# A change to a kernel

A Trainium2 kernel in raw Bass. Each change is traced through the code before it is run; then its result is given, and at the end why.

## The inputs

From the reference program:

~~~python
kernel_name = 'mk_seq_preln_d1_jaxref_r8_3b5cac'
_drawn_inputs = setup_inputs
def setup_inputs(seed: int=0):
    np.random.seed(seed)
    _w = jnp.asarray
    def _L0_attn_setup():
        import jax, jax.numpy as jnp
        import numpy as np
        B, T, C, H = (2, 256, 128, 16)
        D = C // H
        def _alibi_slopes(n_heads):
            return 2.0 ** (-(8.0 / n_heads) * jnp.arange(1, n_heads + 1, dtype=jnp.float32))
        key = jax.random.key(seed)
        k1, k2, k3 = jax.random.split(key, 3)
        return {'x': jax.random.normal(k1, (B, T, C), dtype=jnp.float32), 'w_attn': jax.random.normal(k2, (C, 3 * C), dtype=jnp.float32) * 0.02, 'b_attn': jnp.zeros((3 * C,), dtype=jnp.float32), 'w_proj': jax.random.normal(k3, (C, C), dtype=jnp.float32) * 0.02, 'b_proj': jnp.zeros((C,), dtype=jnp.float32)}
    _L0_attn_in = _L0_attn_setup()
    def _L0_ffn_setup():
        import jax, jax.numpy as jnp
        import numpy as np
        TEMPERATURE = 0.5
        CAPACITY_FACTOR = 1.25
        TOP_K = 1
        key = jax.random.key(seed)
        ks = jax.random.split(key, 5)
        B, S, D, H, E = (4, 256, 128, 256, 8)
        s = 0.02
        return {'x': jax.random.normal(ks[0], (B, S, D), jnp.float32), 'gate_w': jax.random.normal(ks[1], (E, D), jnp.float32) * s, 'gate_b': jnp.zeros((E,), jnp.float32), 'rms_w': jnp.ones((E,), jnp.float32), 'w1': jax.random.normal(ks[2], (E, D, H), jnp.float32) * s, 'b1': jnp.zeros((E, H), jnp.float32), 'w2': jax.random.normal(ks[3], (E, H, D), jnp.float32) * s, 'b2': jnp.zeros((E, D), jnp.float32)}
    _L0_ffn_in = _L0_ffn_setup()
    _d = {'L0_attn_x': _L0_attn_in['x'], 'L0_attn_w_attn': _L0_attn_in['w_attn'], 'L0_attn_b_attn': _L0_attn_in['b_attn'], 'L0_attn_w_proj': _L0_attn_in['w_proj'], 'L0_attn_b_proj': _L0_attn_in['b_proj'], 'L0_ffn_gate_w': _L0_ffn_in['gate_w'], 'L0_ffn_gate_b': _L0_ffn_in['gate_b'], 'L0_ffn_rms_w': _L0_ffn_in['rms_w'], 'L0_ffn_w1': _L0_ffn_in['w1'], 'L0_ffn_b1': _L0_ffn_in['b1'], 'L0_ffn_w2': _L0_ffn_in['w2'], 'L0_ffn_b2': _L0_ffn_in['b2']}
    _x0 = _d['L0_attn_x']
    _d['L0_attn_x'] = jax.random.normal(jax.random.fold_in(jax.random.key(seed), 1), (4, 512, 128), dtype=_x0.dtype)
    del _x0
    return _d
def setup_inputs(seed=0):
    import zlib
    import numpy as np
    out = dict(_drawn_inputs(seed))
    spreads = {'L0_attn_b_attn': (0.0, 0.392),
     'L0_attn_b_proj': (0.0, 0.1),
     'L0_ffn_gate_b': (0.0, 0.8),
     'L0_ffn_rms_w': (1.0, 0.6),
     'L0_ffn_b1': (0.0, 0.1),
     'L0_ffn_b2': (0.0, 0.1)}
    factors = {'L0_attn_w_attn': 4.022, 'L0_ffn_gate_w': 8.0}
    for name, (base, spread) in spreads.items():
        noise = np.random.default_rng([zlib.crc32(name.encode()), seed]).standard_normal(out[name].shape)
        drawn = base * np.exp(spread * noise) if base else spread * noise
        out[name] = jnp.asarray(drawn.astype(out[name].dtype))
    for name, factor in factors.items():
        out[name] = (out[name] * factor).astype(out[name].dtype)
    return out
~~~

## The kernel

This version passes the check below. Parts that the changes do not touch are left out, as marked.

~~~python
from contextlib import ExitStack
from concourse import mybir
ALU = mybir.AluOpType
ACT = mybir.ActivationFunctionType
AX = mybir.AxisListType
F32 = mybir.dt.float32
F32R = mybir.dt.float32r
BF16 = mybir.dt.bfloat16
I32 = mybir.dt.int32
P = 128
QUADS = 4
QR = P // QUADS
TERMS = 3
MASKED = -3.0e38
MASKED_SCORE = -1.0e30
HALF = P // 2
EPS_LN = 1e-5
EPS_F32 = 1.1920929e-07
EPS_GATE = 1e-6
RSQRT_GUESS = 0x5F3759DF
V_BANKS, A_BANKS = 3, 3
KINDS = 3
ROW_D, ROW_Q, CONST_TERM = 16, 4, 3
ALIBI_D, MAX_D = 4, 6
MAX_ROWS = MAX_D * ROW_D + CONST_TERM
C_IDENT, C_MASK, C_KEY, C_QUERY, C_QUAD, C_CORNER = 0, 128, 640, 1152, 1156, 1160
PLACES = 16
EARLY_PLAN = {
    "max": (-1, 0, 2, 3, 4, 5, 6, 8, 9, 9, 11), "take_max": (12,),
    "exp": (4, 4, 5, 6, 8, 8, 9, 11, 12, 14), "pv": (11, 15), "pv_last": (0,),
}
FIRST_PLAN = {
    "max": (-1, -1, -1, -1, -1, -1, 0, 1, 2, 3, 4), "take_max": (6,),
    "exp": (0, 1, 2, 3, 4, 5, 6, 7, 9, 10), "pv": (9, 12), "pv_last": (0,),
}
LATER_PLAN = {
    "max": (-1, -1, 2, 3, 4, 5, 6, 7, 9, 10, 11), "take_max": (13,),
    "exp": (4, 5, 6, 7, 8, 9, 10, 10, 13, 15), "pv": (12, 15), "pv_last": (0,),
}
STAGES = {
    "y_low": (2, 14, 0), "y_high": (0, 4, 1), "y_norm": (0, 5, 1), "attention": (0, 7, 1),
    "z_norm": (0, 13, 1), "z": (0, 15, 1), "logits": (2, 4, 1), "route": (3, 4, 1), "gates": (3, 15, 1),
    "ffn": (1, 14, 2), "x_stats": (0, 15, -1), "x_norm": (1, 7, -1), "x": (1, 10, -1), "k": (1, 12, -1),
    "q": (1, 15, -1), "v": (1, 14, -1), "b2": (2, 15, 0),
}
AHEAD = ("x_stats", "x_norm", "x", "k", "q", "v")
SCALAR_STAGES = {
    "k_high": (1, 7, -1), "q_high": (1, 9, -1), "gates": (3, 6, 1),
}
TILES = (5, 1, 5, 5)
LAST_TILES = (2, 2, 4)
FFN1_AT = (1, 1, 2, 2, 4)
FFN2_AT = (4, 7, 9, 11, 14)
FFN_TAIL_AT, LOGITS_TAIL_AT = 4, 8
SPLIT_TILES, SPLIT_RING, FFN2_LAG = 14, 4, 3
def due(stages, b, s, k, batches):
    return [(name, b - behind) for name, (step, place, behind) in stages.items()
            if (s, k) == (step, place) and 0 <= b - behind < batches
            and not (name in AHEAD and b - behind == 1)]
def block_kernel(nc, x, w_attn, w_proj, w1, w2, columns, rows, consts, out):
    B, T, C = x.shape
    H = 16
    D = C // H
    NT = w2.shape[1]
    E = (columns.shape[1] - NT - 2) // 2
    TB = T // P
    SETS = H // QUADS
    KIND_UNITS = [[(0,), (1,), (2,), (3,)], [(0,), (1,), (2,), (3,)], [(0, 1), (2, 3)]]
    EXP_UNITS = [(kind, quads) for kind in range(KINDS) for quads in KIND_UNITS[kind]]
    KIND_END = [4, 8, 10]
    UNITS = len(EXP_UNITS)
    HB = 6
    Q_LOADS = 16 * TERMS
    K_LOADS = 16 * 2
    K_LOW_LOADS = 16
    assert C == P and T == 512 and D == 8 and NT == 16
    MAX_UNITS = [(3, (0,)), (2, (0,)), (3, (1,)), (2, (1,)), (1, (0, 1)), (3, (2,)), (2, (2,)),
                 (3, (3,)), (2, (3,)), (1, (2, 3)), (0, (0, 1, 2, 3))]
    KEY_BLOCKS = [[0], [1, 3], [2]]
    KIND_AT = [0, 512, 1024]
    PCOLS = 1280
    with ExitStack() as ctx:
        def sb(name, shape, dt=F32):
            return ctx.enter_context(nc.sbuf_tensor(name, shape, dt))
        def bank(name):
            return ctx.enter_context(nc.psum_tensor(name, [P, 512], F32))
        def sem(name):
            return ctx.enter_context(nc.semaphore(name))
        cst = sb("cst", [P, C_QUAD + QUADS])
        ident = cst[:, C_IDENT:C_IDENT + P]
        zeros = sb("zeros", [P, T])
        ident_bf = sb("ident_bf", [P, P], BF16)
        score_mask = sb("score_mask", [P, P], BF16)
        w_attn_sb = sb("w_attn_sb", [P, 3 * C])
# ... lines 95 to 98 left out
        w1_lo = sb("w1_lo", [P, NT * P], F32R)
        w2_sb = sb("w2_sb", [P, NT, C])
        cols_sb = sb("cols_sb", [P, 2 * E + NT + 2])
        gate_sb = cols_sb[:, 0:E]
        b2_cols = cols_sb[:, E:2 * E]
        b1_cols = cols_sb[:, 2 * E:2 * E + NT]
        bq = cols_sb[:, 2 * E + NT:2 * E + NT + 1]
        bk = cols_sb[:, 2 * E + NT + 1:2 * E + NT + 2]
        gate_parts = sb("gate_parts", [P, 2 * E], F32R)
        rows_sb = sb("rows_sb", [P, 2 * C + 2 * E])
        bv_rows = rows_sb[:, 0:C]
        b_proj_rows = rows_sb[:, C:2 * C]
        gate_b_rows = rows_sb[:, 2 * C:2 * C + E]
        rms_rows = rows_sb[:, 2 * C + E:2 * C + 2 * E]
        b2_sum = sb("b2_sum", [P, 1])
        x_in = sb("x_in", [P, TB, C])
        stats1 = sb("stats1", [P, TB, 6])
        mv1 = sb("mv1", [P, TB, 2])
        rstd1 = sb("rstd1", [P, TB])
        xn = sb("xn", [P, TB, C])
        xT_hi = sb("xT_hi", [P, T], F32R)
        xT_lo = sb("xT_lo", [P, T], F32R)
        q_full = sb("q_full", [P, T])
        k_full = sb("k_full", [P, T])
        q_hi = sb("q_hi", [P, T], F32R)
        q_lo = sb("q_lo", [P, T], F32R)
        k_hi = sb("k_hi", [P, T], F32R)
        k_lo = sb("k_lo", [P, T], F32R)
        q_stack = [sb(f"q_stack{i}", [P, SETS, T], F32R) for i in range(2)]
        k_stack = sb("k_stack", [P, SETS, QUADS, T], F32R)
        w2_hi = k_stack[:, 0, :, :].rearrange("p q t -> p (q t)")
# ... lines 130 to 165 left out
        v_ring = [bank(f"v_ring{i}") for i in range(V_BANKS)]
        a_ring = [bank(f"a_ring{i}") for i in range(A_BANKS)]
        pv_bank = bank("pv_bank")
        ffn_bank = bank("ffn_bank")
# ... lines 170 to 176 left out
        wa_loaded = sem("wa_loaded")
        rows_loaded = sem("rows_loaded")
        wp_loaded = sem("wp_loaded")
        w1_loaded = sem("w1_loaded")
        w2_loaded = sem("w2_loaded")
        xres_loaded = sem("xres_loaded")
        q_loaded = sem("q_loaded")
        first_q_loaded = sem("first_q_loaded")
        k_loaded = [[sem(f"k_loaded{half}{q}") for q in range(QUADS)] for half in range(2)]
        k_low_loaded = [[sem(f"k_low_loaded{half}{q}") for q in range(QUADS)] for half in range(2)]
        m_loaded = sem("m_loaded")
        stored = sem("stored")
        wa_split = sem("wa_split")
        w1_split = sem("w1_split")
        w2_split = sem("w2_split")
        hidden_split = sem("hidden_split")
        v_const = sem("v_const")
        zeros_set = sem("zeros_set")
        mask_ready = sem("mask_ready")
        q_const = sem("q_const")
        k_const = sem("k_const")
        v_filled = sem("v_filled")
        v_freed = sem("v_freed")
        e_filled = sem("e_filled")
        e_freed = sem("e_freed")
        g_filled = sem("g_filled")
        g_freed = sem("g_freed")
        dve_step = sem("dve_step")
        xn_ready = sem("xn_ready")
        xT_ready = sem("xT_ready")
        q_ready = sem("q_ready")
        k_ready = sem("k_ready")
        q_split = sem("q_split")
        k_split = sem("k_split")
        pool_step = sem("pool_step")
        v_ready = sem("v_ready")
# ... lines 213 to 237 left out
        def q_count(b):
            return Q_LOADS * (b + SETS - 2 if b else 0) + 16 * max(0, b - 2)
        def next_set(b, s):
            return (b, s + 1) if s < SETS - 1 else (b + 1, 0)
        def plan(n):
            return FIRST_PLAN if n == 0 else EARLY_PLAN if n <= SETS else LATER_PLAN
        def planned(b, s, k, what):
            return [unit for unit, place in enumerate(plan(SETS * b + s)[what]) if place == k]
        def maxima_due(n, k):
            units = []
            for ahead in (1, 2):
                for unit, place in enumerate(plan(n + ahead - 1)["max"]):
                    at = place if (n + ahead) % SETS else max(place, 0)
                    if at == k - PLACES * (ahead - 1) and n + ahead < SETS * B:
                        units.append(((n + ahead) // SETS, (n + ahead) % SETS, unit))
            return units
        def chunk(b, s):
            n = SETS * b + s - SETS - 1
            if n < 0:
                return 0, range(0)
            sizes = LAST_TILES if b == B - 1 and s > 0 else TILES
            first = sum(sizes[:n % SETS])
            return n // SETS, range(first, first + sizes[n % SETS])
        def send_k(queue, part, half, g, q, loaded):
            rows = QR * q + half * QR // 2
            queue.dma_start(k_stack[ROW_Q * q + g::ROW_D, 2 * half:2 * half + 2, q, :].bitcast(F32),
                            part[rows:rows + QR // 2, :].bitcast(F32)).then_inc(loaded, 16)
        def send_max(queue, row, part, b, s):
            queue.dma_start(q_stack[b % 2][row:row + ROW_D - CONST_TERM:ROW_Q, s, :].bitcast(F32),
                            part[:].bitcast(F32)).then_inc(m_loaded, 16)
        def send_q(queue, g, part, s, loaded):
            queue.dma_start(q_stack[0][g::ROW_Q, s, :].bitcast(F32), part[s::SETS, :].bitcast(F32)).then_inc(loaded, 16)
        def inverse_sqrt(engine, settle, y, src, scale, eps, v, t, fused=False):
            settle(engine.tensor_scalar(v, src, scale, eps, ALU.mult, ALU.add))
            settle(engine.tensor_scalar(y.bitcast(I32), v.bitcast(I32), -0.5, float(RSQRT_GUESS), ALU.mult, ALU.add))
# ... lines 273 to 284 left out
        def _(sp):
            def load_x(b):
                if b >= 1:
                    sp.wait_ge(xn_ready, b)
                sp.dma_start(x_in[:], x_view[b]).then_inc(x_loaded, 16)
            def load_x_next():
                sp.dma_start(x_next, x_view[1]).then_inc(x_next_loaded, 16)
            def load_residual(b):
                if b >= 1:
                    sp.wait_ge(xb_ready, b)
                sp.dma_start(x_res[:], x_view[b]).then_inc(xres_loaded, 16)
            def load_q(b):
# ... lines 297 to 300 left out
                if b == 1:
                    sp.wait_ge(q_const, SETS * (b + 1))
                for g, part in ((0, 0), (1, 0), (2, 1)):
                    sp.wait_ge(q_split, 2 * b + part + 1)
                    sp.dma_start(q_stack[b % 2][g::ROW_Q, :, :].bitcast(F32),
                                 (q_hi, q_lo)[part][:].bitcast(F32)).then_inc(q_loaded, 16)
            def load_rest_of_q(sets):
                sp.wait_ge(q_split, 2)
                for s in sets:
                    for g, part in ((0, q_hi), (1, q_hi), (2, q_lo)):
                        send_q(sp, g, part, s, q_loaded)
            def load_k(b, half, quads=range(QUADS)):
                if b == 0:
                    sp.wait_ge(k_const, QUADS * (half + 1))
                else:
                    sp.wait_ge(e_filled, UNITS * (SETS * (b - 1) + 2 * half + 2))
                sp.wait_ge(k_split, 2 * b + 1)
                for q in quads:
                    for g in (0, 2):
                        send_k(sp, k_hi, half, g, q, k_loaded[half][q])
            def load_max(b, s):
                sp.wait_ge(m_ready, SETS * b + s + 1)
                send_max(sp, MAX_ROWS, m_hi, b, s)
                if (b, s) != (0, 0):
                    send_max(sp, MAX_ROWS + ROW_D, m_lo, b, s)
            def store(b):
                sp.wait_ge(result_ready, b + 1)
                sp.dma_start(out_view[b], result[:]).then_inc(stored, 16)
            load_x(0)
            sp.dma_start(cst[:, C_KEY:], consts[:, C_KEY:C_CORNER]).then_inc(cst_loaded, 16)
            sp.dma_start(w_attn_sb[:], w_attn).then_inc(wa_loaded, 16)
            sp.dma_start(corner, consts[:, C_CORNER:]).then_inc(corner_loaded, 16)
            sp.dma_start(cst[:, C_MASK:C_KEY], consts[:, C_MASK:C_KEY]).then_inc(mask_loaded, 16)
            sp.dma_start(cols_sb[:], columns).then_inc(rows_loaded, 16)
            sp.dma_start(rows_sb[:], rows.to_broadcast([P, rows.shape[1]])).then_inc(rows_loaded, 16)
            load_x_next()
            sp.dma_start(w1_sb[:], w1).then_inc(w1_loaded, 16)
            load_k(0, 0, [0])
            sp.wait_ge(q_const, SETS)
            sp.wait_ge(q_split, 1)
            send_q(sp, 0, q_hi, 0, first_q_loaded)
            send_q(sp, 1, q_hi, 0, first_q_loaded)
            load_k(0, 0, [3])
            load_rest_of_q((1, 2))
            load_k(0, 1)
            load_max(0, 0)
            for b in range(B):
                for s in range(SETS):
                    if s == 0 and b >= 1:
                        load_k(b, 1)
                        load_residual(b)
                        if b + 1 < B:
                            load_x(b + 1)
                    if s == 1 and b >= 2:
                        store(b - 2)
                    if s == 2 and b + 1 < B:
                        load_k(b + 1, 0)
                        load_q(b + 1)
# ... lines 359 to 369 left out
        def _(pool):
            def split(src, hi, lo, done, step):
                pool.tensor_copy(hi, src).then_inc(done, 1)
                pool.wait_ge(done, step + 1)
                pool.tensor_tensor(lo, src, hi.bitcast(F32), ALU.subtract).then_inc(done, 1)
            def split_low(b, part):
                full, hi, lo, parts, loads, count = (
                    (k_full, k_hi, k_lo, k_split, k_low_loaded[0] + k_low_loaded[1], K_LOW_LOADS * b),
                    (q_full, q_hi, q_lo, q_split, [q_loaded], q_count(b)))[part]
                pool.wait_ge(parts, 2 * b + 1)
                if b >= 1:
                    for loaded in loads:
                        pool.wait_ge(loaded, count)
                pool.tensor_tensor(lo[:], full[:], hi[:].bitcast(F32), ALU.subtract).then_inc(parts, 1)
            def set_ones(tile, e):
                slots = tile[:].rearrange("p n (s e) q i -> p (n s) e q i", e=2)[:, :, e, :, :]
                pool.memset(slots[:, :, :, 16 + 8 * e:24 + 8 * e], 1.0).then_inc(v_const, 1)
            def load_k_low(b, half):
                if b == 0:
                    pool.wait_ge(k_const, QUADS * (half + 1))
                else:
                    pool.wait_ge(e_filled, UNITS * (SETS * (b - 1) + 2 * half + 2))
                pool.wait_ge(k_split, 2 * b + 2)
                for q in range(QUADS):
                    send_k(pool, k_lo, half, 1, q, k_low_loaded[half][q])
            steps = [0]
            def settle(ins):
                steps[0] += 1
                ins.then_inc(pool_step, 1)
                pool.wait_ge(pool_step, steps[0])
            def x_rstd(b):
                pool.wait_ge(x_stats_ready, b + 1)
                inverse_sqrt(pool, settle, rstd1[:], mv1[:, :, 1], 1.0, EPS_LN, var[:, 0, :], var[:, 1, :])
                pool.sem_inc(x_rstd_ready, 1)
            def z_rstd(b):
                pool.wait_ge(z_stats_ready, b + 1)
                inverse_sqrt(pool, settle, rstd2[:], mv2[:, :, 1], 1.0, EPS_LN, var[:, 0, :], var[:, 1, :])
                pool.sem_inc(z_rstd_ready, 1)
            def mask_probs(n):
                pool.wait_ge(e_freed, UNITS * n + KIND_END[0])
                triangle = probs[:, n % 2, :, 0:P]
                pool.affine_select(out=triangle, in_=triangle, compare_op=ALU.is_ge, fill=0.0, base=0,
                                   pattern=[[0, QUADS], [1, P]], channel_multiplier=-1).then_inc(probs_masked, 1)
            def norm_logits(b):
                pool.wait_ge(square_ready, b + 1)
                inverse_sqrt(pool, settle, inverse_rms[:], mean_square[:], 1.0 / E, EPS_F32, var[:, 0, :], var[:, 1, :])
                settle(pool.tensor_tensor(lg2[:], lg[:], inverse_rms[:].unsqueeze(2).to_broadcast([P, TB, E]), ALU.mult))
                pool.tensor_tensor(lg[:], lg2[:], rms_rows.unsqueeze(1).to_broadcast([P, TB, E]),
                                   ALU.mult).then_inc(logits_normed, 1)
            pool.memset(zeros[:], 0.0).then_inc(zeros_set, 1)
            pool.wait_ge(zeros_set, 1)
            pool.affine_select(out=ident, in_=zeros[:, 0:P], compare_op=ALU.not_equal, fill=1.0, base=0,
                               pattern=[[1, P]], channel_multiplier=-1).then_inc(ident_set, 1)
            pool.affine_select(out=ident_bf[:], in_=zeros[:, 0:P], compare_op=ALU.not_equal, fill=1.0, base=0,
                               pattern=[[1, P]], channel_multiplier=-1).then_inc(mask_ready, 1)
            pool.affine_select(out=score_mask[:], in_=zeros[:, 0:P], compare_op=ALU.is_ge, fill=MASKED_SCORE, base=0,
                               pattern=[[1, P]], channel_multiplier=-1).then_inc(mask_ready, 1)
            pool.wait_ge(xT_ready, 1)
            settle(pool.memset(v_ones[0][:], 0.0))
            for e in range(2):
                set_ones(v_ones[0], e)
            load_k_low(0, 0)
            load_k_low(0, 1)
            settle(pool.memset(v_ones[1][:], 0.0))
            for e in range(2):
                set_ones(v_ones[1], e)
            def residual(b):
                pool.wait_ge(xres_loaded, 16 * (b + 1))
                if b >= 1:
                    pool.wait_ge(x2_ready, b)
                pool.tensor_tensor(xb_res[:], x_res[:], b_proj_rows.unsqueeze(1).to_broadcast([P, TB, C]),
                                   ALU.add).then_inc(xb_ready, 1)
            for b in range(B):
                for s in range(SETS):
                    if b == 0 and s == 0:
                        pool.wait_ge(w1_loaded, 16)
                        split(w1_sb[:], w1_hi[:], w1_lo[:], w1_split, 0)
                        pool.wait_ge(rows_loaded, 32)
                        split(gate_sb, gate_parts[:, 0:E], gate_parts[:, E:2 * E], w1_split, 2)
                    if s == 0 and b >= 1:
# ... lines 450 to 469 left out
        def _(act):
            uses = [0]
            def a_bank():
                uses[0] += 1
                return a_ring[(uses[0] - 1) % A_BANKS]
# ... lines 475 to 484 left out
            def evacuate_pv(b, half):
                act.wait_ge(pv_done, SETS * b + 2 * half + 2)
                if b >= 1:
                    act.wait_ge(y_norm_ready, 2 * (b - 1) + half + 1)
                act.activation(y_raw[:, half, :], pv_bank[:], ACT.Copy).then_inc(pv_evacuated, 1)
            def gelu_tile(b, m):
                n = NT * b + m
                act.wait_ge(g_filled, n + 1)
                if b == 0 and m == 0:
                    act.wait_ge(rows_loaded, 32)
                    act.wait_ge(w1_split, 2)
                if n >= HB:
                    act.wait_ge(ffn2_done, n - HB + 1)
                act.activation(hidden[:, n % HB, :], a_bank()[:], ACT.Gelu,
                               bias=b1_cols[:, m:m + 1]).then_inc(g_freed, 1)
            def evacuate_ffn(b):
                act.wait_ge(ffn2_done, NT * (b + 1))
                if b == 0:
                    act.wait_ge(b2_ready, 1)
                else:
                    act.wait_ge(result_ready, b)
                act.activation(ffn_T[:], ffn_bank[:], ACT.Identity, bias=b2_sum[:, 0:1]).then_inc(ffn_evacuated, 1)
            def gate_exponentials(b):
                act.wait_ge(gate_in, b + 1)
                act.activation(lge[:], lg2[:], ACT.Exp, scale=2.0).then_inc(gate_exp, 1)
            def split_high(b, part):
                full, hi, ready, parts, loads, count = (
                    (k_full, k_hi, k_ready, k_split, k_loaded[0] + k_loaded[1], K_LOADS * b),
                    (q_full, q_hi, q_ready, q_split, [q_loaded], q_count(b)))[part]
                act.wait_ge(ready, b)
                if b >= 1:
                    for loaded in loads:
                        act.wait_ge(loaded, count)
                act.activation(hi[:], full[:], ACT.Copy).then_inc(parts, 1)
            def q_constants(i):
                for s in range(SETS):
                    act.activation(q_stack[i][:, s, :], corner, ACT.Identity,
                                   bias=cst[:, C_QUERY + s:C_QUERY + s + 1]).then_inc(q_const, 1)
            def k_constants(half, quads):
                for q in quads:
                    act.activation(k_stack[:, 2 * half:2 * half + 2, q, :],
                                   cst[:, C_KEY:C_KEY + T].unsqueeze(1).to_broadcast([P, 2, T]),
                                   ACT.Copy, scale=cst[:, C_QUAD + q:C_QUAD + q + 1]).then_inc(k_const, 1)
            act.wait_ge(zeros_set, 1)
            act.activation(lge[:], zeros[:, 0:TB * E].rearrange("p (n e) -> p n e", n=TB), ACT.Exp)
            act.wait_ge(cst_loaded, 16)
            k_constants(0, (0, 1))
            act.wait_ge(wa_loaded, 16)
            act.activation(w_attn_hi[:], w_attn_sb[:], ACT.Copy).then_inc(wa_split, 1)
            k_constants(0, (2, 3))
            act.wait_ge(corner_loaded, 16)
            q_constants(0)
            act.wait_ge(k_const, QUADS)
            act.wait_ge(k_split, 1)
            for q in (1, 2):
                for g in (0, 2):
                    send_k(act, k_hi, 0, g, q, k_loaded[0][q])
            act.wait_ge(q_const, SETS)
            act.wait_ge(q_split, 2)
            send_q(act, 2, q_lo, 0, first_q_loaded)
            k_constants(1, range(QUADS))
            q_constants(1)
            act.wait_ge(m_ready, 1)
            send_max(act, MAX_ROWS + ROW_D, m_lo, 0, 0)
            for b in range(B):
                for s in range(SETS):
                    if s == 1 and b >= 2:
                        evacuate_ffn(b - 2)
                    fb, tiles = chunk(b, s)
                    for i, m in enumerate(tiles):
                        if s == 0 and i == 2:
                            evacuate_pv(b - 1, 1)
                        gelu_tile(fb, m)
                    if s == 0 and b >= 1 and not tiles:
                        evacuate_pv(b - 1, 1)
                    if s == 2:
# ... lines 561 to 581 left out
        def _(pe):
            uses = [0]
            a_uses = []
            def v_bank():
                n = uses[0]
                uses[0] += 1
                if n >= V_BANKS:
                    pe.wait_ge(v_freed, n - V_BANKS + 1)
                return v_ring[n % V_BANKS]
            def a_bank(freed, count):
                n = len(a_uses)
                a_uses.append((freed, count))
                if n >= A_BANKS:
                    pe.wait_ge(*a_uses[n - A_BANKS])
                return a_ring[n % A_BANKS]
            def split_product(dst, lhs, rhs):
                pe.matmul(dst, lhs[0], rhs[0], start=True, stop=False)
                pe.matmul(dst, lhs[0], rhs[1], start=False, stop=False)
                return pe.matmul(dst, lhs[1], rhs[0], start=False, stop=True)
            def idle_products(count):
                for _ in range(count):
                    pe.matmul(ffn_bank[:], unused[:, 0, 0:P], unused[:, 0, :], start=True, stop=True)
            def transpose_x(b):
                pe.wait_ge(xn_ready, b + 1)
                if b == 0:
                    pe.wait_ge(ident_set, 1)
                dst = v_bank()
                for n in range(TB):
                    last = pe.transpose(dst[:, n * P:(n + 1) * P], xn[:, n, :], ident)
                last.then_inc(v_filled, 1)
            def project_qk(b, part):
                pe.wait_ge(xT_ready, b + 1)
                if b == 0:
                    pe.wait_ge(wa_split, 2)
                cols = slice(part * C, (part + 1) * C)
                dst = v_bank()
                split_product(dst[:], (w_attn_hi[:, cols], w_attn_lo[:, cols]),
                              (xT_hi[:], xT_lo[:])).then_inc(v_filled, 1)
            def project_v(b):
                cols = slice(2 * C, 3 * C)
                dst = v_bank()
                for n in range(TB):
                    tok = slice(n * P, (n + 1) * P)
                    last = split_product(dst[:, tok], (xT_hi[:, tok], xT_lo[:, tok]),
                                         (w_attn_hi[:, cols], w_attn_lo[:, cols]))
                last.then_inc(v_filled, 1)
            def max_unit(b, s, k):
                if k == 0 and b < 2 and s == 0:
                    pe.wait_ge(q_const, SETS * (b + 1))
                if k == 0 and b == 0 and s % 2 == 0:
                    pe.wait_ge(k_const, QUADS * (s // 2 + 1))
                if k == 0 and b == 0 and s == 0:
                    pe.wait_ge(first_q_loaded, Q_LOADS)
                elif k == 0 and b == 0 and s < SETS - 1:
                    pe.wait_ge(q_loaded, Q_LOADS * (SETS - 2))
                elif k == 0:
                    pe.wait_ge(q_loaded, q_count(b + 1))
                n, quads = MAX_UNITS[k]
                if n == TB - 1 and s % 2 == 0:
                    pe.wait_ge(k_loaded[s // 2][quads[0]], K_LOADS * (b + 1))
                    pe.wait_ge(k_low_loaded[s // 2][quads[0]], K_LOW_LOADS * (b + 1))
                cols = P * (n + 1)
                dst = v_bank()[:, 0:len(quads) * cols].rearrange("p (q t) -> p q t", t=cols)
                pe.matmul(dst, q_stack[b % 2][:, s, n * P:(n + 1) * P],
                          k_stack[:, s, quads[0]:quads[-1] + 1, 0:cols], start=True, stop=True).then_inc(v_filled, 1)
            def transpose_max(b, s):
                n = SETS * b + s
                pe.wait_ge(max_ready, n + 1)
                dst = v_bank()
                pe.transpose(dst[0:TB * QUADS, 0:P], row_max[:, n % 2, :], ident).then_inc(v_filled, 1)
            def exp_unit(b, s, k):
                n = SETS * b + s
                kind, quads = EXP_UNITS[k]
                if n == 0 and kind == 1:
                    pe.wait_ge(mask_ready, 2)
                if k == 0:
                    pe.wait_ge(m_loaded, 32 * (n + 1))
# ... lines 659 to 674 left out
                pe.matmul(diagonal, ident_bf[:], score_mask[:].unsqueeze(1).to_broadcast([P, blocks, P]),
                          start=False, stop=True, skip_group_check=True).then_inc(e_filled, 1)
            def pv(b, s, kind):
                n = SETS * b + s
                if kind == 0:
# ... lines 680 to 701 left out
            def transpose_y(b, half):
                pe.wait_ge(pv_evacuated, 2 * b + half + 1)
                dst = v_bank()
                for n in range(TB):
                    last = pe.transpose(dst[:, n * P:(n + 1) * P], y_raw[:, half, n * P:(n + 1) * P], ident)
                last.then_inc(v_filled, 1)
            def transpose_y_norm(b):
                pe.wait_ge(y_norm_ready, 2 * (b + 1))
                dst = v_bank()
                for n in range(TB):
                    last = pe.transpose(dst[:, n * P:(n + 1) * P], y_norm[:, n * P:(n + 1) * P], ident)
                last.then_inc(v_filled, 1)
            def project_y(b):
                pe.wait_ge(yT_ready, b + 1)
                if b == 0:
                    pe.wait_ge(wp_loaded, 16)
                dst = v_bank()
                for n in range(TB):
                    last = pe.matmul(dst[:, n * P:(n + 1) * P], yT[:, n * P:(n + 1) * P], w_proj_sb[:],
                                     start=True, stop=True)
                last.then_inc(v_filled, 1)
            def transpose_z(b):
                pe.wait_ge(z_ready, b + 1)
                dst = v_bank()
                for n in range(TB):
                    last = pe.transpose(dst[:, n * P:(n + 1) * P], z[:, n, :], ident)
                last.then_inc(v_filled, 1)
            def logits(b):
                pe.wait_ge(zT_ready, b + 1)
# ... lines 731 to 733 left out
                for n in range(TB):
# ... lines 735 to 737 left out
                    last = pe.matmul(sums, zT_lo[:, tok], gate_parts[:], start=False, stop=True)
                last.then_inc(v_filled, 1)
            def ffn1(b, m):
                n = NT * b + m
                if m == 0:
                    pe.wait_ge(zT_ready, b + 1)
                dst = a_bank(g_freed, n + 1)
                cols = slice(m * P, (m + 1) * P)
                split_product(dst[:], (w1_hi[:, cols], w1_lo[:, cols]), (zT_hi[:], zT_lo[:])).then_inc(g_filled, 1)
            def ffn2(b, m):
                n = NT * b + m
                pe.wait_ge(g_freed, n + 1)
                if b == 0 and m == 0:
                    pe.wait_ge(w2_loaded, 16)
                if b >= 1 and m == 0:
                    pe.wait_ge(ffn_evacuated, b)
                pe.matmul(ffn_bank[:], w2_sb[:, m, :], hidden[:, n % HB, :], start=(m == 0),
                          stop=(m == NT - 1)).then_inc(ffn2_done, 1)
# ... lines 756 to 769 left out
            def transpose_ffn(b):
                pe.wait_ge(ffn_evacuated, b + 1)
                dst = v_bank()
                for n in range(TB):
                    last = pe.transpose(dst[:, n * P:(n + 1) * P], ffn_T[:, n * P:(n + 1) * P], ident)
                last.then_inc(v_filled, 1)
            def side(b, s, k):
                for stage, of in due(STAGES, b, s, k, B):
# ... lines 778 to 793 left out
                    if stage == "q":
                        project_qk(of, 0)
                    if stage == "k":
                        project_qk(of, 1)
                    if stage == "v":
                        project_v(of)
                fb, tiles = chunk(b, s)
                for m, at in zip(tiles, FFN1_AT):
                    if k == at:
                        ffn1(fb, m)
                for m, at in zip(tiles, FFN2_AT):
                    if k == at:
                        ffn2(fb, m)
            pe.wait_ge(warm_set, 1)
            idle_products(18)
            transpose_x(0)
            idle_products(3)
            project_qk(0, 1)
            project_qk(0, 0)
            project_v(0)
            transpose_x(1)
            for k in range(len(MAX_UNITS)):
                max_unit(0, 0, k)
            transpose_max(0, 0)
            project_qk(1, 1)
            project_qk(1, 0)
            project_v(1)
            for k in range(PLACES):
                for unit in maxima_due(-1, k):
                    if unit[1] == 1:
                        max_unit(*unit)
            for b in range(B):
                for s in range(SETS):
                    n = SETS * b + s
                    for k in range(PLACES):
                        side(b, s, k)
                        for unit in maxima_due(SETS * b + s, k):
                            max_unit(*unit)
                        if planned(b, s, k, "take_max") and next_set(b, s)[0] < B:
                            transpose_max(*next_set(b, s))
                        for unit in planned(b, s, k, "exp"):
                            exp_unit(b, s, unit)
                        for kind in planned(b, s, k, "pv"):
                            pv(b, s, kind)
                        if planned(b, s, k, "pv_last") and n >= 1:
                            pv((n - 1) // SETS, (n - 1) % SETS, KINDS - 1)
            pv(B - 1, SETS - 1, KINDS - 1)
            tiles = range(sum(LAST_TILES), NT)
            for i, m in enumerate(tiles):
# ... lines 843 to 865 left out
        def _(dve):
            uses = [0]
            steps = [0]
            def v_bank():
                uses[0] += 1
                dve.wait_ge(v_filled, uses[0])
                return v_ring[(uses[0] - 1) % V_BANKS]
            def settle(ins):
                steps[0] += 1
                ins.then_inc(dve_step, 1)
                dve.wait_ge(dve_step, steps[0])
            def split(src, hi, lo, freed, ready):
                settle(dve.tensor_copy(hi, src))
                settle(dve.tensor_tensor(lo, src, hi.bitcast(F32), ALU.subtract))
                dve.sem_inc(freed, 1)
                dve.sem_inc(ready, 1)
            def statistics(src, stats, mv, ready):
                for n in range(TB):
                    ins = dve.bn_stats(stats[:, n, :], src[:, n, :])
                settle(ins)
                for n in range(TB):
                    ins = dve.bn_aggr(mv[:, n, :], stats[:, n, :])
                ins.then_inc(ready, 1)
            def normalise(src, mv, rstd, dst, ready):
                for n in range(TB):
                    ins = dve.tensor_scalar(dst[:, n, :], src[:, n, :], mv[:, n, 0:1], rstd[:, n:n + 1],
                                            ALU.subtract, ALU.mult)
                ins.then_inc(ready, 1)
            def take_x(b):
                if b == 1:
                    dve.wait_ge(x_next_loaded, 16)
                else:
                    dve.wait_ge(x_loaded, 16 * max(b, 1))
                if b >= 1:
                    dve.wait_ge(xn_ready, b)
                statistics(x_next if b == 1 else x_in, stats1, mv1, x_stats_ready)
            def root_x(b):
                dve.wait_ge(x_stats_ready, b + 1)
                inverse_sqrt(dve, settle, rstd1[:], mv1[:, :, 1], 1.0, EPS_LN, rt[:, 0, :], rt[:, 1, :], fused=True)
                dve.sem_inc(x_rstd_ready, 1)
            def root_z(b):
                dve.wait_ge(z_stats_ready, b + 1)
                inverse_sqrt(dve, settle, rstd2[:], mv2[:, :, 1], 1.0, EPS_LN, rt[:, 0, :], rt[:, 1, :], fused=True)
                dve.sem_inc(z_rstd_ready, 1)
            def normalise_x(b):
                dve.wait_ge(x_stats_ready, b + 1)
                dve.wait_ge(x_rstd_ready, b + 1)
                if b >= 1:
                    dve.wait_ge(xT_ready, b)
                normalise(x_next if b == 1 else x_in, mv1, rstd1, xn, xn_ready)
            def normalise_z(b):
                dve.wait_ge(z_stats_ready, b + 1)
                dve.wait_ge(z_rstd_ready, b + 1)
                normalise(x2[b % 2], mv2, rstd2, z, z_ready)
            def take_xT(b):
                bank_ = v_bank()
                split(bank_[:], xT_hi[:], xT_lo[:], v_freed, xT_ready)
            def take_q(b):
                bank_ = v_bank()
                dve.wait_ge(q_split, 2 * b)
                settle(dve.tensor_scalar(q_full[:], bank_[:], bq, float(D) ** -0.5, ALU.add, ALU.mult))
                dve.sem_inc(v_freed, 1)
                dve.sem_inc(q_ready, 1)
            def first_parts():
                dve.wait_ge(rows_loaded, 32)
                bank_ = v_bank()
                settle(dve.tensor_scalar(k_hi[:], bank_[:], bk, None, ALU.add))
                dve.sem_inc(k_split, 1)
                settle(dve.scalar_tensor_tensor(out=k_lo[:], in0=bank_[:], scalar=bk, in1=k_hi[:].bitcast(F32),
                                                op0=ALU.add, op1=ALU.subtract))
                dve.sem_inc(k_split, 1)
                dve.sem_inc(v_freed, 1)
                bank_ = v_bank()
                settle(dve.tensor_scalar(q_full[:], bank_[:], bq, float(D) ** -0.5, ALU.add, ALU.mult))
                dve.sem_inc(v_freed, 1)
                dve.tensor_copy(q_hi[:], q_full[:]).then_inc(q_split, 1)
                dve.wait_ge(q_split, 1)
                dve.tensor_tensor(q_lo[:], q_full[:], q_hi[:].bitcast(F32), ALU.subtract).then_inc(q_split, 1)
            def low_weights():
                dve.wait_ge(wa_split, 1)
                dve.tensor_tensor(w_attn_lo[:], w_attn_sb[:], w_attn_hi[:].bitcast(F32),
                                  ALU.subtract).then_inc(wa_split, 1)
            def take_k(b):
                bank_ = v_bank()
                dve.wait_ge(k_split, 2 * b)
                settle(dve.tensor_scalar(k_full[:], bank_[:], bk, None, ALU.add))
                dve.sem_inc(v_freed, 1)
                dve.sem_inc(k_ready, 1)
            def take_v(b):
                bank_ = v_bank()
                if b < 2:
                    dve.wait_ge(v_const, 2 * (b + 1))
                else:
                    dve.wait_ge(pv_done, SETS * (b - 1))
                for s in range(SETS):
                    at = 8 * (s % 2)
                    src = bank_[:].rearrange("p (n q s i) -> p n q s i", n=TB, q=QUADS, s=SETS)[:, :, :, s, :]
                    bias = bv_rows.rearrange("p (a q s i) -> p a q s i", a=1, q=QUADS, s=SETS)[:, :, :, s, :]
                    ins = dve.tensor_tensor(v_ones[b % 2][:, :, s, :, at:at + D], src,
                                            bias.to_broadcast([P, TB, QUADS, D]), ALU.add)
                settle(ins)
                dve.sem_inc(v_freed, 1)
                dve.sem_inc(v_ready, 1)
            def max_unit(b, s, k):
                n = SETS * b + s
                t, quads = MAX_UNITS[k]
                bank_ = v_bank()
                cols = P * (t + 1)
                for i, q in enumerate(quads):
                    at = i * cols
                    ins = dve.tensor_tensor_reduce(unused[:, (uses[0] - 1) % V_BANKS, at:at + cols],
                                                   bank_[:, at:at + cols],
                                                   cst[:, C_MASK + T - cols:C_MASK + T], 1.0, MASKED,
                                                   ALU.add, ALU.max,
                                                   row_max[:, n % 2, q * TB + t:q * TB + t + 1])
                ins.then_inc(v_freed, 1)
                if k == len(MAX_UNITS) - 1:
                    dve.wait_ge(v_freed, uses[0])
                    dve.sem_inc(max_ready, 1)
            def take_max(b, s):
                n = SETS * b + s
                bank_ = v_bank()
                if n >= 1:
                    dve.wait_ge(m_loaded, 32 * n)
                src = bank_[0:TB * QUADS, 0:P]
                settle(dve.tensor_scalar(m_hi[:], src, -1.0, None, ALU.mult))
                settle(dve.scalar_tensor_tensor(out=m_lo[:], in0=src, scalar=-1.0, in1=m_hi[:].bitcast(F32),
                                                op0=ALU.mult, op1=ALU.subtract))
                dve.sem_inc(v_freed, 1)
                dve.sem_inc(m_ready, 1)
# ... lines 996 to 1004 left out
            def take_yT(b):
                bank_ = v_bank()
                settle(dve.tensor_copy(yT[:], bank_[:]))
                dve.sem_inc(v_freed, 1)
                dve.sem_inc(yT_ready, 1)
            def take_attention(b):
                bank_ = v_bank()
                dve.wait_ge(xb_ready, b + 1)
                settle(dve.tensor_tensor(x2[b % 2][:], bank_[:].rearrange("p (n c) -> p n c", n=TB), xb_res[:], ALU.add))
                dve.sem_inc(v_freed, 1)
                dve.sem_inc(x2_ready, 1)
                statistics(x2[b % 2], stats2, mv2, z_stats_ready)
            def take_zT(b):
                bank_ = v_bank()
                if b >= 1:
                    dve.wait_ge(g_filled, NT * b)
                split(bank_[:], zT_hi[:], zT_lo[:], v_freed, zT_ready)
            def take_logits(b):
# ... lines 1023 to 1028 left out
                settle(dve.tensor_tensor(lg2[:], lg[:], lg[:], ALU.mult))
                dve.tensor_reduce(mean_square[:], lg2[:], AX.X, ALU.add).then_inc(square_ready, 1)
            def route(b):
                dve.wait_ge(logits_normed, b + 1)
                settle(dve.tensor_reduce(rt[:, 3, :], lg[:], AX.X, ALU.max))
                dve.tensor_tensor(lg2[:], lg[:], rt[:, 3, :].unsqueeze(2).to_broadcast([P, TB, E]),
                                  ALU.subtract).then_inc(gate_in, 1)
            def take_gates(b):
                dve.wait_ge(gate_exp, b + 1)
                settle(dve.tensor_reduce(rt[:, 0, :], lge[:], AX.X, ALU.add))
                settle(dve.reciprocal(rt[:, 1, :], rt[:, 0, :]))
                settle(dve.tensor_scalar(rt[:, 2, :], rt[:, 1, :], EPS_GATE, None, ALU.add))
                settle(dve.reciprocal(rt[:, 3, :], rt[:, 2, :]))
                settle(dve.tensor_tensor(gate[b % 2][:], rt[:, 1, :], rt[:, 3, :], ALU.mult))
# ... lines 1043 to 1063 left out
            def side(b, s, k):
                for stage, of in due(STAGES, b, s, k, B):
# ... lines 1066 to 1085 left out
                    if stage == "b2" and of == 0:
                        dve.tensor_reduce(b2_sum[:], b2_cols, AX.X, ALU.add).then_inc(b2_ready, 1)
                    if stage == "x_stats":
                        take_x(of)
                    if stage == "x_norm":
                        normalise_x(of)
                    if stage == "x":
                        take_xT(of)
                    if stage == "q":
                        take_q(of)
                    if stage == "k":
                        take_k(of)
                    if stage == "v":
                        take_v(of)
            dve.memset(unused[:, 0, :], 1.0).then_inc(warm_set, 1)
            take_x(0)
            root_x(0)
            normalise_x(0)
            low_weights()
            take_xT(0)
            take_x(1)
            first_parts()
            take_v(0)
            root_x(1)
            normalise_x(1)
            take_xT(1)
            dve.wait_ge(mask_loaded, 16)
            for k in range(len(MAX_UNITS)):
                max_unit(0, 0, k)
            take_max(0, 0)
            take_k(1)
            take_q(1)
            take_v(1)
            for k in range(PLACES):
                for unit in maxima_due(-1, k):
                    if unit[1] == 1:
                        max_unit(*unit)
            for b in range(B):
                for s in range(SETS):
                    for k in range(PLACES):
                        side(b, s, k)
                        for unit in maxima_due(SETS * b + s, k):
                            max_unit(*unit)
                        if planned(b, s, k, "take_max") and next_set(b, s)[0] < B:
                            take_max(*next_set(b, s))
            take_y(B - 1, 1)
            take_yT(B - 1)
            take_attention(B - 1)
# ... lines 1134 to 1145 left out
def constants(H, T):
    import numpy as np
    SETS = H // QUADS
# ... lines 1149 to 1166 left out
def qk_order(a):
    import numpy as np
    q, k, v = np.split(a.reshape(-1, 3 * P), 3, 1)
    q = q.reshape(-1, QUADS, 4, 8).transpose(0, 3, 1, 2)
    k = k.reshape(-1, QUADS, 2, 2, 8).swapaxes(-1, -2)
    return np.concatenate([q.reshape(-1, P), k.reshape(-1, P), v], 1).reshape(a.shape)
def kernel(**inputs):
# ... lines 1174 to 1178 left out
    E, C, F = w1.shape
# ... lines 1180 to 1194 left out
    args = [nc.dram_tensor(name, v.shape, mybir.dt.from_np(v.dtype), kind="ExternalInput").ap()
            for name, v in arrays.items()]
    args.append(nc.dram_tensor("out", x.shape, F32, kind="ExternalOutput").ap())
# ... lines 1198 to 1201 left out
~~~

## The check

Each version is built for the chip and then run in the instruction-level simulator with its race detector on. The run must end, and the outputs must be finite and agree with the reference within bounds. A version can fail by a data race, a semaphore race, a deadlock, NaN or inf, wrong values, a read of memory that it has not written, or a refusal by the build. The simulator fills memory that was never written with NaN and refuses most reads of bytes that still belong to an earlier tile.

## Change 1, to the kernel above

~~~diff
--- before.py
+++ after.py
@@ -30,8 +30,8 @@
     "exp": (4, 4, 5, 6, 8, 8, 9, 11, 12, 14), "pv": (11, 15), "pv_last": (0,),
 }
 FIRST_PLAN = {
-    "max": (-1, -1, -1, -1, -1, -1, 0, 1, 2, 3, 4), "take_max": (6,),
-    "exp": (0, 1, 2, 3, 4, 5, 6, 7, 9, 10), "pv": (9, 12), "pv_last": (0,),
+    "max": (-1, -1, -1, -1, 0, 1, 2, 3, 4, 5, 6), "take_max": (8,),
+    "exp": (0, 0, 1, 2, 3, 4, 5, 6, 7, 9), "pv": (9, 12), "pv_last": (0,),
 }
 LATER_PLAN = {
     "max": (-1, -1, 2, 3, 4, 5, 6, 7, 9, 10, 11), "take_max": (13,),
@@ -43,7 +43,7 @@
     "ffn": (1, 14, 2), "x_stats": (0, 15, -1), "x_norm": (1, 7, -1), "x": (1, 10, -1), "k": (1, 12, -1),
     "q": (1, 15, -1), "v": (1, 14, -1), "b2": (2, 15, 0),
 }
-AHEAD = ("x_stats", "x_norm", "x", "k", "q", "v")
+AHEAD = {"x_norm": (0, 9), "x": (0, 13), "k": (1, 2), "v": (1, 6), "q": (1, 9)}
 SCALAR_STAGES = {
     "k_high": (1, 7, -1), "q_high": (1, 9, -1), "gates": (3, 6, 1),
 }
@@ -55,8 +55,8 @@
 SPLIT_TILES, SPLIT_RING, FFN2_LAG = 14, 4, 3
 def due(stages, b, s, k, batches):
     return [(name, b - behind) for name, (step, place, behind) in stages.items()
-            if (s, k) == (step, place) and 0 <= b - behind < batches
-            and not (name in AHEAD and b - behind == 1)]
+            if 0 <= b - behind < batches and not (name == "x_stats" and b - behind == 1)
+            and (s, k) == (AHEAD.get(name, (step, place)) if b - behind == 1 else (step, place))]
 def block_kernel(nc, x, w_attn, w_proj, w1, w2, columns, rows, consts, out):
     B, T, C = x.shape
     H = 16
@@ -111,6 +111,7 @@
         gate_b_rows = rows_sb[:, 2 * C:2 * C + E]
         rms_rows = rows_sb[:, 2 * C + E:2 * C + 2 * E]
         b2_sum = sb("b2_sum", [P, 1])
+        bq_scaled = sb("bq_scaled", [P, 1])
         x_in = sb("x_in", [P, TB, C])
         stats1 = sb("stats1", [P, TB, 6])
         mv1 = sb("mv1", [P, TB, 2])
@@ -194,6 +195,7 @@
         zeros_set = sem("zeros_set")
         mask_ready = sem("mask_ready")
         q_const = sem("q_const")
+        bias_scaled = sem("bias_scaled")
         k_const = sem("k_const")
         v_filled = sem("v_filled")
         v_freed = sem("v_freed")
@@ -340,6 +342,8 @@
             sp.wait_ge(q_split, 1)
             send_q(sp, 0, q_hi, 0, first_q_loaded)
             send_q(sp, 1, q_hi, 0, first_q_loaded)
+            sp.wait_ge(q_split, 2)
+            send_q(sp, 2, q_lo, 0, first_q_loaded)
             load_k(0, 0, [3])
             load_rest_of_q((1, 2))
             load_k(0, 1)
@@ -424,6 +428,8 @@
                                pattern=[[1, P]], channel_multiplier=-1).then_inc(mask_ready, 1)
             pool.affine_select(out=score_mask[:], in_=zeros[:, 0:P], compare_op=ALU.is_ge, fill=MASKED_SCORE, base=0,
                                pattern=[[1, P]], channel_multiplier=-1).then_inc(mask_ready, 1)
+            pool.wait_ge(rows_loaded, 32)
+            pool.tensor_scalar(bq_scaled[:], bq, float(D) ** -0.5, None, ALU.mult).then_inc(bias_scaled, 1)
             pool.wait_ge(xT_ready, 1)
             settle(pool.memset(v_ones[0][:], 0.0))
             for e in range(2):
@@ -516,6 +522,14 @@
                     for loaded in loads:
                         act.wait_ge(loaded, count)
                 act.activation(hi[:], full[:], ACT.Copy).then_inc(parts, 1)
+            def first_high_parts():
+                act.wait_ge(rows_loaded, 32)
+                act.wait_ge(v_filled, 2)
+                act.activation(k_hi[:], v_ring[1][:], ACT.Identity, bias=bk).then_inc(k_split, 1)
+                act.wait_ge(bias_scaled, 1)
+                act.wait_ge(v_filled, 3)
+                act.activation(q_hi[:], v_ring[2][:], ACT.Identity, bias=bq_scaled[:, 0:1],
+                               scale=float(D) ** -0.5).then_inc(q_split, 1)
             def q_constants(i):
                 for s in range(SETS):
                     act.activation(q_stack[i][:, s, :], corner, ACT.Identity,
@@ -534,14 +548,12 @@
             k_constants(0, (2, 3))
             act.wait_ge(corner_loaded, 16)
             q_constants(0)
+            first_high_parts()
             act.wait_ge(k_const, QUADS)
             act.wait_ge(k_split, 1)
             for q in (1, 2):
                 for g in (0, 2):
                     send_k(act, k_hi, 0, g, q, k_loaded[0][q])
-            act.wait_ge(q_const, SETS)
-            act.wait_ge(q_split, 2)
-            send_q(act, 2, q_lo, 0, first_q_loaded)
             k_constants(1, range(QUADS))
             q_constants(1)
             act.wait_ge(m_ready, 1)
@@ -601,6 +613,10 @@
             def idle_products(count):
                 for _ in range(count):
                     pe.matmul(ffn_bank[:], unused[:, 0, 0:P], unused[:, 0, :], start=True, stop=True)
+            def idle_units(count):
+                for _ in range(count):
+                    pe.matmul(ffn_bank[:], ident_bf[:], ident_bf[:].unsqueeze(1).to_broadcast([P, TB, P]),
+                              start=True, stop=True)
             def transpose_x(b):
                 pe.wait_ge(xn_ready, b + 1)
                 if b == 0:
@@ -811,13 +827,13 @@
             project_qk(0, 1)
             project_qk(0, 0)
             project_v(0)
-            transpose_x(1)
+            idle_products(16)
+            pe.wait_ge(mask_ready, 1)
             for k in range(len(MAX_UNITS)):
                 max_unit(0, 0, k)
+                idle_units(1)
+            idle_units(2)
             transpose_max(0, 0)
-            project_qk(1, 1)
-            project_qk(1, 0)
-            project_v(1)
             for k in range(PLACES):
                 for unit in maxima_due(-1, k):
                     if unit[1] == 1:
@@ -929,17 +945,15 @@
             def first_parts():
                 dve.wait_ge(rows_loaded, 32)
                 bank_ = v_bank()
-                settle(dve.tensor_scalar(k_hi[:], bank_[:], bk, None, ALU.add))
-                dve.sem_inc(k_split, 1)
+                dve.wait_ge(k_split, 1)
                 settle(dve.scalar_tensor_tensor(out=k_lo[:], in0=bank_[:], scalar=bk, in1=k_hi[:].bitcast(F32),
                                                 op0=ALU.add, op1=ALU.subtract))
                 dve.sem_inc(k_split, 1)
                 dve.sem_inc(v_freed, 1)
                 bank_ = v_bank()
+                dve.wait_ge(q_split, 1)
                 settle(dve.tensor_scalar(q_full[:], bank_[:], bq, float(D) ** -0.5, ALU.add, ALU.mult))
                 dve.sem_inc(v_freed, 1)
-                dve.tensor_copy(q_hi[:], q_full[:]).then_inc(q_split, 1)
-                dve.wait_ge(q_split, 1)
                 dve.tensor_tensor(q_lo[:], q_full[:], q_hi[:].bitcast(F32), ALU.subtract).then_inc(q_split, 1)
             def low_weights():
                 dve.wait_ge(wa_split, 1)
@@ -1107,15 +1121,10 @@
             first_parts()
             take_v(0)
             root_x(1)
-            normalise_x(1)
-            take_xT(1)
             dve.wait_ge(mask_loaded, 16)
             for k in range(len(MAX_UNITS)):
                 max_unit(0, 0, k)
             take_max(0, 0)
-            take_k(1)
-            take_q(1)
-            take_v(1)
             for k in range(PLACES):
                 for unit in maxima_due(-1, k):
                     if unit[1] == 1:
~~~

### Trace

1. Hunks in order.
- `FIRST_PLAN`: set (0,1) max places, `take_max` 6→8, exp places of n=0.
- `AHEAD` becomes a dict, and `due` places batch-1 stages at (0,9), (0,13), (1,2), (1,6), (1,9); `x_stats` of batch 1 stays skipped.
- New `bq_scaled` [P,1] and semaphore `bias_scaled`.
- SP: waits `q_split` 2, then sends `q_lo` on `first_q_loaded`.
- Pool: waits `rows_loaded` 32, writes `bq_scaled`.
- ACT: `first_high_parts` reads `v_ring[1]` and `v_ring[2]`, writes `k_hi` and `q_hi`; its `send_q` and two waits go.
- PE: new `idle_units` writing `ffn_bank`; batch-1 prologue work removed; `idle_products(16)` and `mask_ready` 1 added.
- DVE: `first_parts` stops writing `k_hi` and `q_hi`; batch-1 prologue calls removed.

2. Prologue ring. PE fills: `transpose_x(0)` bank 0 (`v_filled` 1), K bank 1 (2), Q bank 2 (3), V bank 0, 11 max units, `transpose_max`. DVE takes them in the same order: `take_xT(0)`, two in `first_parts`, `take_v(0)`, 11 units, `take_max`. ACT's waits for `v_filled` 2 and 3 match banks 1 and 2.

3. Do ACT and DVE collide on a bank? The Trainium skill, "PSUM — Partial Sum Buffer", states that two engines reading one bank at once collide. DVE waits `k_split` 1 before reading bank 1 and `q_split` 1 before reading bank 2. Both increments are attached to ACT's activations, so the reads are serial. `v_freed` follows DVE's settled read, so PE's next write also follows ACT's read.

4. First readers and legality. `bq_scaled` is written by Pool from SBUF after `rows_loaded` 32, and ACT reads it after `bias_scaled` 1. ACT writing F32R with a pointer bias is the form `q_constants` uses; here the source is PSUM, which ACT may read. `q_lo = q_full − q_hi` and `k_lo = bank + bk − k_hi` absorb any rounding difference in the high part. The last `q_lo` instruction reads `q_full` after `settle`. `idle_units` uses bf16 operands with 512 output columns, and `mask_ready` 1 is the `ident_bf` write.

5. SP's new send. `first_q_loaded` still gets 3×16 = 48 = `Q_LOADS`. SP waits `q_const` 4 before writing `q_stack[0]`, which covers the wait dropped from ACT. Does `load_k(0,0,[3])` now sitting behind `q_split` 2 form a cycle? `q_split` 2 needs ACT's `q_hi`, which needs Pool's `bias_scaled`; Pool raises it before any wait on compute. No cycle.

6. Maxima order. Both engines use `maxima_due`. At n=−1, units 0..3 of set (0,1) are due at k=15 (place −1 = 15−16). Units 4..10 come at n=0, k=0..6, with `take_max` at 8. Exp places (0,0,1,…,7,9) end kind 0 at place 2 and kind 1 at place 6, before `pv` at 9 and 12.

7. Batch-1 stages. `normalise_x(1)` runs at (0,9), `x` at (0,13), `k` at (1,2), `v` at (1,6), `q` at (1,9). PE and DVE share `due`, and both call `side` before the maxima, so the ring order agrees. `due(SCALAR_STAGES…)` has names outside `AHEAD` and is unchanged. `split_high(1,·)` waits `ready` ≥ 1, which `take_k(1)` and `take_q(1)` still raise. `xT_hi` is overwritten by `take_xT(1)` only after DVE has consumed bank fills that follow `project_v(0)`.

8. Does moving `take_k(1)` and `take_q(1)` into set (0,1) close a cycle through ACT? The call sites of `split_high` and the ACT exp order (lines 561 to 581), the Pool loop (450 to 469), the SP tail (359 to 369) and the `side` bodies are left out.
- By the plan constants, `k_high` is at (1,7) and `q_high` at (1,9).
- `k_ready` needs PE's `project_qk(1,1)` at place 2, ahead of set-1 exps at places (4,4,5,6,8,8,9,11,…) under `EARLY_PLAN`.
- `q_ready` needs PE's `side(0,1,9)`, which comes before PE's exp unit 6 at place 9.
- PE before place 9 has issued units 0..5. With a ring of 3, unit 5 needs ACT to have freed unit 2.
- If the ACT place is read as a PE place or as the unit index 9, ACT has by then done at least units 0..5, so PE reaches place 9.
- DVE's `take_q(1)` waits only on `v_filled`, `q_split` 2 and, in `settle`, its own `dve_step`. No cycle appears in the printed lines.

9. Counting semaphores raised by two engines. `k_split` goes ACT 1, DVE 2, ACT 3, Pool 4.
- Can 3 come before 2? `split_high(1,0)` waits `k_ready` 1, raised on DVE after `first_parts`.
- `q_split` 2 is attached to the DVE subtract. ACT's third increment waits `q_ready` 1 from `take_q(1)`, which itself waits `q_split` 2. Ordered.
- `x_rstd_ready` 2 comes from `root_x(1)` in the prologue. Pool's `x_rstd(2)` waits for the stats of batch 2 at b=1.

10. Overwrite of `k_hi` and `q_hi` for batch 1. `split_high(1,·)` waits all `k_loaded` ≥ 32 and `q_loaded` ≥ `q_count(1)` = 48×3 = 144.
- `first_q_loaded` readers of `q_lo` and `q_hi` are covered, because PE waited 48 at `max_unit(0,0,0)` and ACT's later `v`/`e` waits follow it.
- The set-3 q load (lines left out) is unchanged.

11. Does `normalise_x(1)` at (0,9) overwrite anything live?
- It writes `xn` after `xT_ready` 1.
- It reads `mv1`, which next changes at `take_x(2)` (b=1, (0,15)) after `xn_ready` 2, and `rstd1`, which next changes at Pool's `x_rstd(2)`, after the stats of that `take_x(2)`.
- It reads `x_next`, whose allocation is left out. `load_x_next` passes `x_next` without `[:]`, while `load_x` passes `x_in[:]`; `corner` is passed the same bare way. That is how views such as `w2_hi` are passed, so `x_next` may alias another tensor.
- The read now falls after DVE has passed set-(0,1) max units, while exps of set 0 write `probs` and Pool masks it. An alias onto `probs` would race, but the aliased tensor is not printed, so this stays a risk and not a finding.

12. Does SP stall? In b=0, s=2, `load_k(1,0)` waits `e_filled` 20 and `k_split` 3, and `load_q(1)` waits `q_split` 3 and 4. `e_filled` 20, `k_split` 3 and `q_split` 3 arrive from set (0,1), and `q_split` 4 from Pool's `split_low(1, 1)` at s=2, before `load_max` of later sets is needed, as they do for later batches. `ffn_bank` idle writes all precede `ffn2(0,0)`, which has `start=True`, and matmuls complete in order per the Trainium skill, "TensorE: Matmul & The Clock Gate".

13. Weighing. The printed lines order every new access. The riskiest printed one is ACT reading `v_ring[1]` and `v_ring[2]` beside DVE, closed by `dve.wait_ge(k_split, 1)` and `dve.wait_ge(q_split, 1)`. Residual risks are the later read of `x_next` if it aliases an exp-written buffer (a data race) and the unprinted ACT and Pool loops (a deadlock). The forecast is a pass, with moderate confidence.

Verdict before the run: it passes the check (chance of passing: 57 in 100).

### Result

The version passed the check.

## Why change 1 passed

A near version failed with a data race:

~~~text
PsumBankConflict: PSUM bank conflict (core 0): DVE READ(v_ring2) and the earlier Activation READ(v_ring2) both use PSUM bank 2, partitions 0-31, and nothing orders them: the earlier instruction is Activation instruction #12 and engine DVE is only synchronized with Activation instructions through #11.
Prior Instruction I-714 : ACT Activation wait:S[v_filled]>=3 out=[dt.float32r@q_hi_set:[[512, 128], [1, 512]]] in=[dt.float32@v_ring2_set:[[512, 128], [1, 512]], dt.float32@bq_scaled_set:[[1, 128], [1, 1]], 0.3535533905932738, 0] func=ActivationFunctionType.Identity  update:S[q_split]++1
[cut]
~~~

From that version to this one:

~~~diff
--- before.py
+++ after.py
@@ -614,4 +614,8 @@
                 for _ in range(count):
                     pe.matmul(ffn_bank[:], unused[:, 0, 0:P], unused[:, 0, :], start=True, stop=True)
+            def idle_units(count):
+                for _ in range(count):
+                    pe.matmul(ffn_bank[:], ident_bf[:], ident_bf[:].unsqueeze(1).to_broadcast([P, TB, P]),
+                              start=True, stop=True)
             def transpose_x(b):
                 pe.wait_ge(xn_ready, b + 1)
@@ -825,7 +829,9 @@
             project_v(0)
             idle_products(16)
+            pe.wait_ge(mask_ready, 1)
             for k in range(len(MAX_UNITS)):
                 max_unit(0, 0, k)
-                idle_products(1)
+                idle_units(1)
+            idle_units(2)
             transpose_max(0, 0)
             for k in range(PLACES):
@@ -946,6 +952,6 @@
                 dve.sem_inc(v_freed, 1)
                 bank_ = v_bank()
+                dve.wait_ge(q_split, 1)
                 settle(dve.tensor_scalar(q_full[:], bank_[:], bq, float(D) ** -0.5, ALU.add, ALU.mult))
-                dve.wait_ge(q_split, 1)
                 dve.sem_inc(v_freed, 1)
                 dve.tensor_tensor(q_lo[:], q_full[:], q_hi[:].bitcast(F32), ALU.subtract).then_inc(q_split, 1)
~~~

The change makes ACT a second reader of two PSUM banks that DVE also reads: `first_high_parts` reads `v_ring[1]` after `v_filled` 2 and `v_ring[2]` after `v_filled` 3, the same counts that DVE's `v_bank()` waits for in `first_parts`. `v_filled` orders each engine after PE only, not after one another. The rule comes from the Trainium skill, "PSUM — Partial Sum Buffer": two engines on one bank and quadrant at once collide, reads against reads included, and colliding readers mostly get wrong data.

The kernel holds because DVE waits before each read. `dve.wait_ge(k_split, 1)` precedes the read of bank 1, and `dve.wait_ge(q_split, 1)` precedes `tensor_scalar(q_full[:], bank_[:], bq, ...)` on bank 2. Both increments are attached to ACT's activations, so they fire on completion. `v_freed` follows DVE's settled read, so PE's next write to the bank also follows ACT's read.

The near version placed `dve.wait_ge(q_split, 1)` after the `q_full` instruction. That protected the read of `q_hi` and the release of the bank, but not DVE's own read. The message names that pair: I-714, the activation from `v_ring2` into `q_hi` that raises `q_split`, is ACT instruction #12, and DVE was synchronized only through #11, the `k_hi` activation reached through `k_split` (ten activations precede it in ACT's prologue). The other lines that differ do not touch `v_ring2`: they replace the idle matmuls inside the max loop, which read `unused` while DVE's `max_unit` writes it, with `idle_units` on `ident_bf`. In the printed lines of the kernel before the change only DVE read these banks. Message and skill page agree; the chip was not run.

The trace in hindsight. Step 3 decided it: it named both waits ahead of DVE's reads, and the near version failed with the `q_split` wait misplaced. Step 5 is false in "Pool raises it before any wait on compute": `pool.wait_ge(zeros_set, 1)`, a wait on Pool's own memset, comes first; no cycle follows from it. Step 10 leans on later `v` waits of ACT that the printed lines do not show: ACT's only printed `v_filled` waits, at 2 and 3, are for fills that precede `max_unit(0, 0, 0)`. The order it claims holds through `act.wait_ge(m_ready, 1)` and the wait on `q_ready` in `split_high`. Steps 8, 10 and 12 rested on left-out lines (the ACT, Pool and SP loops, `load_q`), and step 11 guessed that `x_next` is an alias. The simulator pass settles both open doubts for this schedule: no race on the later `x_next` read and no deadlock through the unprinted loops.

To carry over. When a change adds a second engine as reader of a PSUM bank, check that one engine waits on the other's completion increment before its own read of the bank. A shared wait on the matmul's semaphore, or a wait placed after the read, does not order the two readers.
